# A change to a kernel

A Trainium2 kernel in raw Bass. Each change is traced through the code before it is run; then its result is given, and at the end why.

## The inputs

From the reference program:

~~~python
kernel_name = 'mk_gnn_resnorm_d4_gnn_r16_1fafc5'
~~~

The reference program's inputs, by name, type and shape:

~~~text
x: float32 [3125, 96]
src: int32 [53125]
dst: int32 [53125]
edge_attr_32: float32 [53125, 32]
L1_gnn_W1_msg: float32 [96, 96]
L1_gnn_W1_edge: float32 [32, 96]
L1_gnn_W1_root: float32 [96, 96]
L1_gnn_b1: float32 [96]
L1_gnn_W2_msg: float32 [96, 96]
L1_gnn_W2_edge: float32 [32, 96]
L1_gnn_W2_root: float32 [96, 96]
L1_gnn_b2: float32 [96]
L3_gnn_W1: float32 [96, 96]
L3_gnn_b1: float32 [96]
L3_gnn_gn_weight: float32 [96]
L3_gnn_gn_bias: float32 [96]
L3_gnn_gn_mean_scale: float32 [96]
L3_gnn_W2: float32 [96, 96]
L3_gnn_b2: float32 [96]
~~~

## The kernel

This version passes the check below. Parts that the changes do not touch are left out, as marked.

~~~python
import concourse.bass as bass
from concourse import mybir
from contextlib import ExitStack
F32 = mybir.dt.float32
# ... lines 5 to 11 stand in the diff
N, F, DE, E = 3125, 96, 32, 53125
P = 125
T = N // P
C = E // P
LO = 2048.0
NEG = -3.0e38
MAGIC = 1.5 * 2.0 ** 23
K = 128
W = 25
S = P // W
NW = N // W
WK = -(-E // (NW * K))
WIN = WK * K
HOTW = T * W + 1
ATW = N + 3
BLK = 4
BANK = 512
G = 5
GE = G * P
HB = 5
EPS = 1e-5
class Chain:
    def __init__(self, eng, sem):
        self.eng, self.sem, self.n = eng, sem, 0
    def __call__(self, ins):
        self.n += 1
        ins.then_inc(self.sem, 1)
        self.eng.wait_ge(self.sem, self.n)
def build(nc, x, src, dst, src_cols, ea_t, w, out):
    top = ExitStack()
    with top:
        def keep(name, shape, dt):
            return top.enter_context(nc.sbuf_tensor(name, shape, dt))
        def sem(name):
# ... lines 46 to 141 stand in the diff
    di, si, pv = sb("di", [P, C], I32), sb("si", [P, C], I32), sb("pv", [P, 1], I32)
    ev = sb("ev", [P, C, 3], F32)
    dstf, srcf, pvf = sb("dstf", [P, C], F32), sb("srcf", [P, C], F32), sb("pvf", [P, 1], F32)
    tile16, sub16 = sb("tile16", [P, C], F16), sb("sub16", [P, C], F16)
    tmp, neq = sb("tmp", [P, C], F32), sb("neq", [P, C], F32)
# ... lines 147 to 153 stand in the diff
    before = sb("before", [P, S, NW], F32)
    hist = sb("hist", [P, S], F32)
    pad = sb("pad", [K, 3 * WK], F32)
    ps = st.enter_context(nc.psum_tensor("hist_ps", [128, BANK], F32))
    ps2 = st.enter_context(nc.psum_tensor("start_ps", [128, BANK], F32))
    s_dst, s_src, s_prev, s_iota, s_ch = (sem(f"k_{n}") for n in ("dst", "src", "prev", "iota", "chain"))
    s_ev, s_mask, s_hot, s_hist, s_part, s_start, s_store = (
        sem(f"k_{n}") for n in ("ev", "mask", "hot", "hist", "part", "start", "store"))
    dst_v, src_v = (a.rearrange("(p c) -> p c", p=P) for a in (dst, src))
    ev_flat = c["ev_d"].rearrange("e a -> (e a)")
    with nc.Block() as block:
        @block.sync
# ... lines 166 to 171 stand in the diff
            sp.wait_ge(s_mask, 1)
            sp.dma_start(c["mask_d"].rearrange("o (p c) -> (o p) c", p=P), mask[:, :]).then_inc(s_store, 16)
            sp.wait_ge(s_store, 48)
        @block.scalar
        def _(act):
            act.wait_ge(s_iota, 1)
            with nc.allow_non_contiguous_dma(reason="the last dst of each partition, single values"):
                act.dma_start(pv[1:P, 0:1], dst_v[0:P - 1, C - 1:C]).then_inc(s_prev, 16)
            act.wait_ge(s_prev, 16)
# ... lines 181 to 194 left out
        def _(v):
            ch = Chain(v, s_ch)
            def tile_of(out, a, size):
# ... lines 198 to 204 stand in the diff
            ch(v.scalar_tensor_tensor(tl[:, :], blk[:, :], -float(T), pidx[0:P, :], ALU.mult, ALU.add))
            for b in range(G):
                v.tensor_scalar(same[:, b, :], blk[:, :].to_broadcast([P, S]), float(b), None, ALU.is_equal)
# ... lines 208 to 250 left out
def table_rounds(c, st, tab):
    nc, sem, at, iota, wbase, start_i = c["nc"], c["sem"], c["at"], tab["iota"], tab["wbase"], tab["start_i"]
    def sb(name, shape, dt):
        return st.enter_context(nc.sbuf_tensor(name, shape, dt))
# ... lines 255 to 258 left out
    ps = st.enter_context(nc.psum_tensor("count_ps", [128, 4, 2, BANK], F32))
# ... lines 260 to 264 left out
    with nc.Block() as block:
        def load_windows(eng, mine):
            def load(q, n):
                first = eng.value_load(start_i[0:1, bass.ds(n, 1)], min_val=0, max_val=E)
                eng.dma_start(win[:, bass.ds(n, 1), :, :].rearrange("p o k a -> p (o k a)"),
                              c["ev_d"][bass.ds(first, WIN), :].rearrange("(p k) a -> p (k a)", p=K)).then_inc(s_win[q], 16)
            for q in mine:
                load(q, q)
            with eng.Fori(1, T) as t:
                for q in mine:
                    eng.wait_ge(s_win[q], 16 * t)
                    eng.sem_inc(s_gate, 1)
                    load(q, t * S + q)
        @block.sync
        def _(sp):
# ... lines 280 to 285 stand in the diff
                def mine(a):
                    return win[:, bass.ds(t * S, S), :, a]
                base = bc(wbase[:, bass.ds(t * S, S)], WK)
                v.wait_ge(s_hot, t * S + 1)
                v.tensor_tensor(key[:, :, :], mine(0), base, ALU.subtract)
                v.tensor_tensor(far[:, :, :], mine(2), base, ALU.subtract).then_inc(s_key, 1)
                v.wait_ge(s_key, 5 * t + 1)
                v.tensor_scalar(lkey[:, :, :], far[:, :, :], float(W - 1), None, ALU.subtract).then_inc(s_key, 1)
# ... lines 294 to 300 left out
                for q in range(S):
                    v.wait_ge(s_bank, S * t + q + 1)
                    for k in range(WK):
                        v.tensor_scalar(low[:, q, k, :], iota[:, 0:128], lkey[:, q, k:k + 1], None, ALU.is_equal)
                        last = v.tensor_scalar(hot[:, q, k, :], iota[:, :], key[:, q, k:k + 1], None, ALU.is_equal)
# ... lines 306 to 319 left out
        def _(act):
            with act.Fori(0, T) as t:
                for q in range(S):
                    n = t * S + q
                    act.wait_ge(s_bank, n + (S + 1))
                    where = bass.ds(n * W, W)
                    act.copy(at[:, 0:FIRST // W, where],
                             ps[0:P, slot[q], 0, 0:FIRST].rearrange("p (h d) -> p h d", d=W))
                    act.copy(at[:, FIRST // W:T, where],
                             ps[0:P, slot[q], 1, 0:T * W - FIRST].rearrange("p (h d) -> p h d", d=W)).then_inc(s_flush, 1)
        @block.gpsimd
        def _(pool):
            pool.sem_inc(s_hot, 1)
            pool.sem_inc(s_bank, S)
            pool.sem_inc(s_flush, S)
            load_windows(pool, range(1, S, 2))
def degrees(c):
    nc, sem, at, ident = c["nc"], c["sem"], c["at"], c["ident"]
    with ExitStack() as st:
        def sb(name, shape, dt):
            return st.enter_context(nc.sbuf_tensor(name, shape, dt))
        ones = sb("deg_ones", [P, 2], F16)
        tri, pidx, fidx = sb("tri", [P, P], F32), sb("d_pidx", [P, 1], F32), sb("d_fidx", [P, P], F32)
        one_row = sb("one_row", [1, P], F32)
        deg, loops, y, e, root = (sb(f"d_{n}", [P, T], F32) for n in ("deg", "loops", "y", "e", "root"))
        ps = st.enter_context(nc.psum_tensor("deg_ps", [128, BANK], F32))
        ps2 = st.enter_context(nc.psum_tensor("end_ps", [128, BANK], F32))
        s_one, s_deg, s_ch, s_end, s_iota, s_root = (sem(f"d_{n}") for n in ("one", "deg", "chain", "end", "iota", "root"))
        s_degc, s_sq = sem("d_degc"), sem("d_sq")
        with nc.Block() as block:
            @block.gpsimd
            def _(pool):
                pool.iota(pidx[:, :], pattern=[[0, 1]], base=0, channel_multiplier=1,
                          allow_small_or_imprecise_dtypes=True).then_inc(s_iota, 1)
                pool.iota(fidx[:, :], pattern=[[1, P]], base=0, channel_multiplier=0,
                          allow_small_or_imprecise_dtypes=True).then_inc(s_iota, 1)
            @block.tensor
            def _(pe):
                pe.wait_ge(s_one, 1)
                for t in range(T):
                    for k in range(T):
                        last = pe.matmul(ps[:, t:t + 1], at[:, k, t * P:t * P + 128], ones[:, 0:1],
                                         start=(k == 0), stop=(k == T - 1))
                last.then_inc(s_deg, 1)
                pe.wait_ge(s_degc, 1)
                pe.matmul(ps2[0:P, 0:T], tri[:, :], deg[:, :], start=True, stop=False)
                pe.matmul(ps2[0:P, 0:T], one_row[:, :], c["start_f"][:, :], start=False, stop=True).then_inc(s_end, 1)
            @block.scalar
            def _(act):
                act.wait_ge(s_sq, 1)
                act.activation(root[:, :], loops[:, :], ACT.Sqrt).then_inc(s_root, 1)
            @block.vector
            def _(v):
# ... lines 373 to 380 left out
                v.tensor_scalar(c["has_in"][:, :], deg[:, :], 1.0, None, ALU.min)
                v.tensor_scalar(loops[:, :], deg[:, :], 1.0, None, ALU.add).then_inc(s_sq, 1)
                v.wait_ge(s_sq, 1)
                flat = at[:, :, :].rearrange("p t d -> p (t d)")
# ... lines 385 to 387 left out
                v.wait_ge(s_root, 1)
                ch(v.reciprocal(y[:, :], root[:, :]))
                ch(v.tensor_tensor(e[:, :], y[:, :], y[:, :], ALU.mult))
# ... lines 391 to 453 stand in the diff
                            pe.wait_ge(s_u, n + k)
# ... lines 455 to 634 stand in the diff
        return sems[-1]
    n_it = C // (G * G)
    slot = [q % 2 for q in range(G)]
    ago = [1, 3] + [2] * (G - 2)
# ... lines 639 to 645 stand in the diff
        mk = sb("mask", [F, G, GE], BF16)
        back = sb("back", [P, G, G * F], F32)
        we = sb("we", [128, F], F32)
        msg = st.enter_context(nc.psum_tensor(f"{tag}_msg", [128, 2, 2, BANK], F32))
        tr = st.enter_context(nc.psum_tensor(f"{tag}_tr", [128, 2, BANK], F32))
        s_w, s_init, s_idx, s_msg, s_scan, s_half, s_tr, s_back, s_gate = (
            sem(f"{tag}_{n}") for n in ("w", "init", "idx", "msg", "scan", "half", "tr", "back", "gate"))
        s_gat, s_ea, s_mk, s_st = ([sem(f"{tag}_{n}{q}") for q in range(G)] for n in ("gat", "ea", "mk", "st"))
        scan_v = c["scan_d"].rearrange("(g j p) f -> g p j f", j=G, p=P)
        with nc.Block() as block:
# ... lines 656 to 686 left out
            def _(pe):
                def messages(i, q):
                    n = i * G + q
                    pe.wait_ge(s_scan, n + (G + 1 - ago[q]))
                    pe.wait_ge(s_ea[q], 16 * i + 16)
                    pe.wait_ge(s_gat[q], 16 * G * i + 16 * G)
# ... lines 693 to 699 stand in the diff
                    n = i * G + q
                    pe.wait_ge(s_back, n + (G + 1 - ago[q]))
                    pe.wait_ge(s_scan, n + (G + 1))
                    for j in range(G):
                        last = pe.transpose(tr[0:P, slot[q], j * F:(j + 1) * F], comb[0:F, q, j * P:(j + 1) * P],
                                            ident[0:F, 0:F])
                    last.then_inc(s_tr, 1)
                pe.wait_ge(s_w, 32)
# ... lines 708 to 735 left out
            def _(act):
                with act.Fori(0, n_it) as i:
                    for q in range(G):
                        n = i * G + q
                        act.wait_ge(s_st[q], 16 * i + 16)
                        act.wait_ge(s_tr, n + (G + 1))
                        act.copy(back[:, q, :], tr[0:P, slot[q], 0:G * F]).then_inc(s_back, 1)
                        act.wait_ge(s_back, n + (G + 1))
                        act.dma_start(scan_v[bass.ds(n, 1), :, :, :].rearrange("o p j f -> (o p) j f"),
                                      back[:, q, :].rearrange("p (j f) -> p j f", f=F)).then_inc(s_st[q], 16)
                for q in range(G):
# ... lines 747 to 775 stand in the diff
            "gn_scale": "L3_gnn_gn_mean_scale", "g_W2": "L3_gnn_W2", "g_b2": "L3_gnn_b2"}
def kernel(**inputs):
# ... lines 778 to 781 left out
    src = np.asarray(inputs["src"])
# ... lines 783 to 797 left out
~~~

## The check

Each version is built for the chip and then run in the instruction-level simulator with its race detector on. The run must end, and the outputs must be finite and agree with the reference within bounds. A version can fail by a data race, a semaphore race, a deadlock, NaN or inf, wrong values, a read of memory that it has not written, or a refusal by the build. The simulator fills memory that was never written with NaN and refuses most reads of bytes that still belong to an earlier tile. The race detector takes semaphore waits and drains, with what follows from them, as order. Queue order serves between TensorE's matmuls and transposes, except in the row-tile case below; on another engine it does not order a compute instruction's write after an earlier compute instruction's read, whatever the distance. It also counts as data races, when nothing orders them, two engines on one PSUM bank and 32-partition quadrant, reads included; two matmuls from different row tiles of one tiling mode into one bank and quadrant; and two Pool instructions in which different Q7 cores both read or both write the same 16 partitions, the cores being counted from each operand's start partition. A wait on an engine's compute instruction covers its earlier compute instructions. Most reads of SBUF or PSUM bytes last written under another tensor's name are refused, padding included.

## Change 1, to the kernel above

~~~diff
--- before.py
+++ after.py
@@ -5,7 +5,6 @@
 F16 = mybir.dt.float16
 BF16 = mybir.dt.bfloat16
 I32 = mybir.dt.int32
-I16 = mybir.dt.int16
 ALU = mybir.AluOpType
 ACT = mybir.ActivationFunctionType
 X_AXIS = mybir.AxisListType.X
@@ -46,96 +45,61 @@
             return top.enter_context(nc.semaphore(name))
         at = keep("counts", [P, T, ATW], F16)
         ident = keep("ident", [128, 128], F32)
+        ident16 = keep("ident16", [P, 2, P], F16)
         dinv = keep("dinv", [P, T], F32)
+        dinv_lo = keep("dinv_lo", [P, T], F32)
         dsqrt = keep("dsqrt", [P, T], F32)
         has_in = keep("has_in", [P, T], F32)
         end_idx = keep("end_idx", [P, T], I32)
         start_f = keep("start_f", [1, T], F32)
         ev_d = nc.dram_tensor("edge_values", (E + WIN, 3), F32).ap()
         mask_d = nc.dram_tensor("segment_mask", (1, E), BF16).ap()
-        y_d = nc.dram_tensor("messages", (N, F), F32).ap()
-        x_d = nc.dram_tensor("x_parked", (N, F), F32).ap()
+        y_d = nc.dram_tensor("messages", (N, 2 * F), F16).ap()
         root_d = nc.dram_tensor("root_parked", (N, F), F32).ap()
         scan_d = nc.dram_tensor("running_max", (E, F), F32).ap()
-        ctx = dict(nc=nc, sem=sem, at=at, ident=ident, dinv=dinv, dsqrt=dsqrt, has_in=has_in,
-                   end_idx=end_idx, start_f=start_f, ev_d=ev_d, mask_d=mask_d, y_d=y_d, x_d=x_d,
+        ctx = dict(nc=nc, sem=sem, at=at, ident=ident, ident16=ident16, dinv=dinv, dinv_lo=dinv_lo, dsqrt=dsqrt, has_in=has_in,
+                   end_idx=end_idx, start_f=start_f, ev_d=ev_d, mask_d=mask_d, y_d=y_d,
                    root_d=root_d, scan_d=scan_d, w=w)
-        build_counts(ctx, src, dst)
+        xs = keep("x_state", [P, T, F], F32)
+        ctx["x_loaded"] = x_loaded = sem("x_loaded")
+        build_counts(ctx, src, dst, xs, x)
         degrees(ctx)
         with ExitStack() as st:
-            xs = st.enter_context(nc.sbuf_tensor("x_state", [P, T, F], F32))
-            load_nodes(ctx, "x0", xs, x)
-            with ExitStack() as s2:
-                hs = hop_state(ctx, s2, "l0")
-                hop_prepare(ctx, "l0p", hs, xs, 1.0, 0.0)
-                hops(ctx, "l0h", hs, 1, True)
-                hop_result(ctx, "l0r", hs, hs["uf"], None)
-                layer_norm(ctx, "l0n", xs, hs["uf"], hs["xa"])
-            with ExitStack() as s2:
-                y1 = s2.enter_context(nc.sbuf_tensor("l1_y", [P, T, F], F32))
-                node_product(ctx, "c1w", xs, y1, "W1_msg", "W1_root", "b1")
-            store_nodes(ctx, "parkx", xs, x_d)
+            hs = hop_state(ctx, st, "l0")
+            hops(ctx, "l0", hs, xs, 1.0, 0.0, 0, 2, norm=xs)
+        node_product(ctx, "c1w", xs, "W1_msg", "W1_root", "b1")
         edge_conv(ctx, "c1", src_cols, ea_t, "W1_edge")
         with ExitStack() as st:
             c1 = st.enter_context(nc.sbuf_tensor("c1", [P, T, F], F32))
-            conv_result(ctx, "c1r", c1)
-            y2 = st.enter_context(nc.sbuf_tensor("l2_y", [P, T, F], F32))
-            node_product(ctx, "c2w", c1, y2, "W2_msg", "W2_root", "b2")
+            conv_result(ctx, "c1r", c1, None)
+            node_product(ctx, "c2w", c1, "W2_msg", "W2_root", "b2")
         edge_conv(ctx, "c2", src_cols, ea_t, "W2_edge")
         with ExitStack() as st:
-            xs = st.enter_context(nc.sbuf_tensor("x_state2", [P, T, F], F32))
-            with ExitStack() as s2:
-                c2 = s2.enter_context(nc.sbuf_tensor("c2", [P, T, F], F32))
-                sc = s2.enter_context(nc.sbuf_tensor("c2s", [P, T, F], F32))
-                conv_result(ctx, "c2r", c2)
-                load_nodes(ctx, "x1", xs, x_d)
-                layer_norm(ctx, "l1n", xs, c2, sc)
+            c2 = st.enter_context(nc.sbuf_tensor("c2", [P, T, F], F32))
+            conv_result(ctx, "c2r", c2, xs)
+        with ExitStack() as st:
             hs = hop_state(ctx, st, "l2")
-            hop_prepare(ctx, "l2p", hs, xs, 0.9, 0.1)
-            hops(ctx, "l2h", hs, 8, True)
-            hop_result(ctx, "l2r", hs, hs["uf"], None)
-            layer_norm(ctx, "l2n", xs, hs["uf"], hs["xa"])
             h = hs["uf"]
-            node_product(ctx, "g1w", xs, h, "g_W1", None, None)
-            hop_prepare(ctx, "g1p", hs, h, 1.0, 0.0)
-            hops(ctx, "g1h", hs, 1, False)
-            hop_result(ctx, "g1r", hs, h, "g_b1")
-            graph_norm(ctx, "gn", h, hs["xa"])
-            node_product(ctx, "g2w", h, h, "g_W2", None, None)
-            hop_prepare(ctx, "g2p", hs, h, 1.0, 0.0)
-            hops(ctx, "g2h", hs, 1, False)
-            hop_result(ctx, "g2r", hs, h, "g_b2")
-            layer_norm(ctx, "l3n", xs, h, hs["xa"])
-            store_nodes(ctx, "out", xs, out)
+            hops(ctx, "l2", hs, xs, 0.9, 0.1, 7, 2, norm=xs)
+            node_product(ctx, "g1w", xs, "g_W1", hs=hs)
+            hops(ctx, "g1", hs, h, 1.0, 0.0, 0, 1, bias="g_b1")
+            node_product(ctx, "g2w", h, "g_W2", hs=hs, graph_norm=True)
+            hops(ctx, "g2", hs, h, 1.0, 0.0, 0, 1, bias="g_b2", norm=xs, out=out)
 def bc(ap, n):
     return ap.unsqueeze(2).to_broadcast([ap.shape[0], ap.shape[1], n])
 def node_view(dram):
     return dram.rearrange("(t p) f -> p t f", p=P)
-def load_nodes(c, tag, sb, dram):
-    s = c["sem"](f"{tag}_ld")
-    with c["nc"].Block() as block:
-        @block.sync
-        def _(sp):
-            sp.dma_start(sb[:, :, :], node_view(dram)).then_inc(s, 16)
-            sp.wait_ge(s, 16)
-def store_nodes(c, tag, sb, dram):
-    s = c["sem"](f"{tag}_st")
-    with c["nc"].Block() as block:
-        @block.sync
-        def _(sp):
-            sp.dma_start(node_view(dram), sb[:, :, :]).then_inc(s, 16)
-            sp.wait_ge(s, 16)
-def build_counts(c, src, dst):
+def build_counts(c, src, dst, xs, x):
     nc = c["nc"]
     with ExitStack() as st:
         def sb(name, shape, dt):
             return st.enter_context(nc.sbuf_tensor(name, shape, dt))
-        tab = dict(iota=sb("iota", [K, HOTW], I16), wbase=sb("wbase", [K, NW], F32), start_i=sb("start_i", [1, NW], I32))
+        tab = dict(iota=sb("iota", [K, HOTW], F16), wbase=sb("wbase", [K, NW], F32), start_i=sb("start_i", [1, NW], I32))
         with ExitStack() as s1:
-            edge_values(c, s1, src, dst, tab)
+            edge_values(c, s1, src, dst, tab, xs, x)
         with ExitStack() as s1:
             table_rounds(c, s1, tab)
-def edge_values(c, st, src, dst, tab):
+def edge_values(c, st, src, dst, tab, xs, x):
     nc, sem, ident = c["nc"], c["sem"], c["ident"]
     def sb(name, shape, dt):
         return st.enter_context(nc.sbuf_tensor(name, shape, dt))
@@ -147,7 +111,9 @@
     mask = sb("mask", [P, C], BF16)
     pidx, fidx = sb("pidx", [K, 1], F32), sb("fidx", [K, K], F32)
     i25 = sb("i25", [P, T], F16)
-    hot_t, hot_s = sb("hot_tile", [P, C, T], F16), sb("hot_sub", [P, C, S], F16)
+    flat = c["at"][:, :, :].rearrange("p t d -> p (t d)")
+    hot_t = flat[:, 0:C * T].rearrange("p (c t) -> p c t", t=T)
+    hot_s = flat[:, C * T + 1:C * (T + S) + 1].rearrange("p (c s) -> p c s", s=S)
     same = sb("same", [P, G, S], F32)
     part, pair = sb("part", [P, G], F32), sb("pair", [P, G, S], F32)
     blk, tl, bin_no = sb("blk", [P, 1], F32), sb("tl", [P, 1], F32), sb("bin_no", [P, S], F32)
@@ -166,6 +132,7 @@
         def _(sp):
             sp.dma_start(di[:, :], dst_v).then_inc(s_dst, 16)
             sp.dma_start(si[:, :], src_v).then_inc(s_src, 16)
+            sp.dma_start(xs[:, :, :], node_view(x)).then_inc(c["x_loaded"], 16)
             sp.wait_ge(s_ev, 1)
             sp.dma_start(ev_flat[0:3 * E].rearrange("(p c) -> p c", p=P), ev[:, :, :].rearrange("p c a -> p (c a)")).then_inc(s_store, 16)
             sp.dma_start(ev_flat[3 * E:3 * (E + WIN)].rearrange("(p c) -> p c", p=K), pad[:, :]).then_inc(s_store, 16)
@@ -198,7 +165,6 @@
                 ch(v.tensor_scalar(out, a, float(size // 2), 1.0 / size, ALU.subtract, ALU.mult))
                 ch(v.tensor_scalar(out, out, MAGIC, MAGIC, ALU.add, ALU.subtract))
             v.memset(pad[:, :], -1.0)
-            v.memset(c["at"][:, :, N:ATW], 0.0)
             v.wait_ge(s_iota, 4)
             v.tensor_scalar(ident[:, :], fidx[:, :], pidx[:, :], None, ALU.is_equal)
             tile_of(blk[:, :], pidx[0:P, :], T)
@@ -280,6 +246,7 @@
             load_windows(sp, range(0, S, 2))
         @block.vector
         def _(v):
+            v.memset(at[:, :, N:ATW], 0.0)
             with v.Fori(0, T) as t:
                 for q in range(S):
                     v.wait_ge(s_win[q], 16 * t + 16)
@@ -391,63 +358,93 @@
                 ch(v.tensor_tensor(e[:, :], e[:, :], loops[:, :], ALU.mult))
                 ch(v.tensor_scalar(e[:, :], e[:, :], -0.5, 1.5, ALU.mult, ALU.add))
                 ch(v.tensor_tensor(c["dinv"][:, :], y[:, :], e[:, :], ALU.mult))
+                v.tensor_scalar(c["dinv_lo"][:, :], c["dinv"][:, :], LO, None, ALU.mult)
+                v.tensor_copy(c["ident16"][:, 0, :], ident[0:P, 0:P])
+                v.tensor_scalar(c["ident16"][:, 1, :], ident[0:P, 0:P], 1.0 / LO, None, ALU.mult)
                 v.scalar_tensor_tensor(c["dsqrt"][:, :], loops[:, :], 1.0 / LO, c["dinv"][:, :], ALU.mult, ALU.mult)
                 v.wait_ge(s_end, 1)
                 ch(v.tensor_scalar(e[:, :], ps2[0:P, 0:T], 1.0, 0.0, ALU.subtract, ALU.max))
                 v.tensor_copy(c["end_idx"][:, :], e[:, :])
+def row_vector(c, name, n):
+    return c["w"][name].rearrange("(o f) -> o f", o=1).to_broadcast([n, F])
 def hop_state(c, st, tag):
     nc = c["nc"]
     def sb(name, shape, dt):
         return st.enter_context(nc.sbuf_tensor(f"{tag}_{name}", shape, dt))
+    wide = sb("wide", [P, N], F32)
     return dict(u=[sb("u0", [P, T, 2 * F], F16), sb("u1", [P, T, 2 * F], F16)], uf=sb("uf", [P, T, F], F32),
-                xa=sb("xa", [P, T, F], F32), clo=sb("clo", [P, HB, F], F32),
+                wide=wide, xa=wide[:, 0:T * F].rearrange("p (t f) -> p t f", f=F), clo=sb("clo", [P, HB, F], F32),
                 cf=sb("cf", [P, T], F32), cl=sb("cl", [P, T], F32))
-def hop_prepare(c, tag, h, xs, keep, teleport):
-    nc, sem, dinv = c["nc"], c["sem"], c["dinv"]
-    s_ch, s_hi, s_uf = sem(f"{tag}_ch"), sem(f"{tag}_hi"), sem(f"{tag}_uf")
-    uf, xa, u = h["uf"], h["xa"], h["u"][0]
-    with nc.Block() as block:
-        @block.vector
-        def _(v):
-            ch = Chain(v, s_ch)
-            ch(v.tensor_tensor(uf[:, :, :], xs[:, :, :], bc(dinv[:, :], F), ALU.mult))
-            ch(v.tensor_scalar(uf[:, :, :], uf[:, :, :], LO, None, ALU.mult))
-            v.sem_inc(s_uf, 1)
-            v.tensor_scalar(xa[:, :, :], uf[:, :, :], teleport, None, ALU.mult)
-            ch(v.scalar_tensor_tensor(h["cf"][:, :], dinv[:, :], LO * keep, dinv[:, :], ALU.mult, ALU.mult))
-            v.tensor_scalar(h["cl"][:, :], h["cf"][:, :], 1.0 / LO, None, ALU.mult)
-            v.wait_ge(s_hi, 1)
-            v.scalar_tensor_tensor(u[:, :, F:2 * F], u[:, :, 0:F], -LO, uf[:, :, :], ALU.mult, ALU.add)
-        @block.scalar
-        def _(act):
-            act.wait_ge(s_uf, 1)
-            act.activation(u[:, :, 0:F], uf[:, :, :], ACT.Copy, scale=1.0 / LO).then_inc(s_hi, 1)
-def hops(c, tag, h, pairs, two):
+class RowNorm:
+    def __init__(self, c, st, tag, xs, sq, n=G):
+        self.c, self.xs, self.n = c, xs, n
+        nc = c["nc"]
+        self.sq = sq
+        self.mean, self.var, self.y, self.e = (
+            st.enter_context(nc.sbuf_tensor(f"{tag}_{k}", [P, n], F32)) for k in ("mean", "var", "y", "e"))
+        self.s_mid, self.s_sq, self.s_var, self.s_root = (c["sem"](f"{tag}_{k}") for k in ("mid", "sq", "var", "root"))
+        self.groups = 0
+    def vector(self, v, ch, g, h):
+        x = self.xs[:, g * self.n:(g + 1) * self.n, :]
+        sq = self.sq
+        mean, var, y, e = (a[:, :] for a in (self.mean, self.var, self.y, self.e))
+        ch(v.tensor_tensor(x, x, h, ALU.add))
+        ch(v.reduce_sum(mean, x, X_AXIS))
+        ch(v.tensor_scalar(mean, mean, 1.0 / F, None, ALU.mult))
+        v.tensor_tensor(x, x, bc(mean, F), ALU.subtract).then_inc(self.s_mid, 1)
+        v.wait_ge(self.s_sq, g + 1)
+        ch(v.reduce_sum(var, sq, X_AXIS))
+        v.tensor_scalar(var, var, 1.0 / F, EPS, ALU.mult, ALU.add).then_inc(self.s_var, 1)
+        v.wait_ge(self.s_root, g + 1)
+        ch(v.reciprocal(y, y))
+        newton(v, ch, y, e, var)
+        return v.tensor_tensor(x, x, bc(y, F), ALU.mult)
+    def scalar(self, act, g):
+        act.wait_ge(self.s_mid, g + 1)
+        act.activation(self.sq, self.xs[:, g * self.n:(g + 1) * self.n, :], ACT.Square).then_inc(self.s_sq, 1)
+        act.wait_ge(self.s_var, g + 1)
+        act.activation(self.y[:, :], self.var[:, :], ACT.Sqrt).then_inc(self.s_root, 1)
+def newton(v, ch, y, e, d):
+    ch(v.tensor_tensor(e, y, y, ALU.mult))
+    ch(v.tensor_tensor(e, e, d, ALU.mult))
+    ch(v.tensor_scalar(e, e, -0.5, 1.5, ALU.mult, ALU.add))
+    ch(v.tensor_tensor(y, y, e, ALU.mult))
+def hops(c, tag, h, x0, keep, teleport, pairs, tail, norm=None, bias=None, out=None):
     nc, sem, at = c["nc"], c["sem"], c["at"]
     u, uf, xa, clo, cf, cl = (h[n] for n in ("u", "uf", "xa", "clo", "cf", "cl"))
-    n_hop = 2 if two else 1
-    step = n_hop * T
+    NG = T // G
     with ExitStack() as st:
         ps = st.enter_context(nc.psum_tensor(f"{tag}_ps", [128, HB, BANK], F32))
+        s_ch, s_pre, s_prehi, s_b = (sem(f"{tag}_{n}") for n in ("ch", "pre", "prehi", "b"))
         s_pe, s_clo, s_w, s_uf, s_hi, s_u = (sem(f"{tag}_{n}") for n in ("pe", "clo", "w", "uf", "hi", "u"))
-        def loop(eng, one):
-            if pairs == 1:
-                for hop in range(n_hop):
-                    for t in range(T):
-                        one(hop, t, hop * T + t + 1)
-            else:
+        s_out, s_stored = sem(f"{tag}_out"), sem(f"{tag}_stored")
+        rn = RowNorm(c, st, f"{tag}_n", norm, u[tail % 2][:, 0:G, :].bitcast(F32)) if norm is not None else None
+        b_sb = st.enter_context(nc.sbuf_tensor(f"{tag}_bias", [P, F], F32)) if bias else None
+        def program(eng, one):
+            if pairs:
                 with eng.Fori(0, pairs) as i:
-                    for hop in range(n_hop):
+                    for hop in range(2):
                         for t in range(T):
-                            one(hop, t, i * step + (hop * T + t + 1))
+                            one(hop, t, i * (2 * T) + (hop * T + t + 1), False)
+            for hop in range(tail):
+                for t in range(T):
+                    one(hop, t, (2 * pairs + hop) * T + t + 1, hop == tail - 1)
         with nc.Block() as block:
             @block.gpsimd
             def _(pool):
-                pool.sem_inc(s_u, T)
                 pool.sem_inc(s_w, HB)
+            @block.sync
+            def _(sp):
+                if bias:
+                    sp.dma_start(b_sb[:, :], row_vector(c, bias, P)).then_inc(s_b, 16)
+                if out is not None:
+                    for g in range(NG):
+                        sp.wait_ge(s_out, g + 1)
+                        sp.dma_start(node_view(out)[:, g * G:(g + 1) * G, :], norm[:, g * G:(g + 1) * G, :]).then_inc(s_stored, 16)
+                    sp.wait_ge(s_stored, 16 * NG)
             @block.tensor
             def _(pe):
-                def one(hop, t, n):
+                def one(hop, t, n, last_hop):
                     pe.wait_ge(s_w, n)
                     for k in range(T):
                         if t == 0:
@@ -455,180 +452,204 @@
                         last = pe.matmul(ps[:, t % HB, 0:2 * F], at[:, k, t * P:t * P + 128], u[hop][:, k, :],
                                          start=(k == 0), stop=(k == T - 1))
                     last.then_inc(s_pe, 1)
-                loop(pe, one)
+                program(pe, one)
             @block.scalar
             def _(act):
-                def one(hop, t, n):
+                for g in range(NG):
+                    gs = slice(g * G, (g + 1) * G)
+                    act.wait_ge(s_pre, g + 1)
+                    act.activation(u[0][:, gs, 0:F], uf[:, gs, :], ACT.Copy, scale=1.0 / LO).then_inc(s_prehi, 1)
+                    act.activation(xa[:, gs, :], uf[:, gs, :], ACT.Copy, scale=teleport).then_inc(s_prehi, 1)
+                def one(hop, t, n, last_hop):
                     b = t % HB
                     act.wait_ge(s_pe, n)
                     act.wait_ge(s_w, n)
                     act.activation(clo[:, b, :], ps[0:P, b, F:2 * F], ACT.Copy, scale=cl[:, t:t + 1]).then_inc(s_clo, 1)
-                    act.wait_ge(s_uf, n)
-                    act.activation(u[(hop + 1) % 2][:, t, 0:F], uf[:, t, :], ACT.Copy, scale=1.0 / LO).then_inc(s_hi, 1)
-                loop(act, one)
-            @block.vector
-            def _(v):
-                def one(hop, t, n):
-                    b = t % HB
-                    v.wait_ge(s_clo, n)
-                    high = v.scalar_tensor_tensor(uf[:, t, :], ps[0:P, b, 0:F], cf[:, t:t + 1], clo[:, b, :],
-                                                  ALU.mult, ALU.add)
-                    high.then_inc(s_w, 1)
-                    v.wait_ge(s_w, n + HB)
-                    v.tensor_tensor(uf[:, t, :], uf[:, t, :], xa[:, t, :], ALU.add).then_inc(s_uf, 1)
-                    v.wait_ge(s_hi, n)
-                    v.scalar_tensor_tensor(u[(hop + 1) % 2][:, t, F:2 * F], u[(hop + 1) % 2][:, t, 0:F], -LO,
-                                           uf[:, t, :], ALU.mult, ALU.add).then_inc(s_u, 1)
-                loop(v, one)
-def hop_result(c, tag, h, res, bias):
-    nc, sem = c["nc"], c["sem"]
-    with ExitStack() as st:
-        s_ch, s_b = sem(f"{tag}_ch"), sem(f"{tag}_b")
-        b = st.enter_context(nc.sbuf_tensor(f"{tag}_bias", [P, F], F32)) if bias else None
-        with nc.Block() as block:
-            if bias:
-                @block.sync
-                def _(sp):
-                    sp.dma_start(b[:, :], c["w"][bias].rearrange("(o f) -> o f", o=1).to_broadcast([P, F])).then_inc(s_b, 16)
+                    if not last_hop:
+                        act.wait_ge(s_uf, n)
+                        act.activation(u[(hop + 1) % 2][:, t, 0:F], uf[:, t, :], ACT.Copy, scale=1.0 / LO).then_inc(s_hi, 1)
+                    elif rn and t % G == G - 1:
+                        rn.scalar(act, t // G)
+                program(act, one)
             @block.vector
             def _(v):
                 ch = Chain(v, s_ch)
-                ch(v.tensor_tensor(res[:, :, :], h["uf"][:, :, :], bc(c["dsqrt"][:, :], F), ALU.mult))
+                dinv = c["dinv"]
+                ch(v.scalar_tensor_tensor(cf[:, :], dinv[:, :], LO * keep, dinv[:, :], ALU.mult, ALU.mult))
+                ch(v.tensor_scalar(cl[:, :], cf[:, :], 1.0 / LO, None, ALU.mult))
+                for g in range(NG):
+                    gs = slice(g * G, (g + 1) * G)
+                    v.tensor_tensor(uf[:, gs, :], x0[:, gs, :], bc(c["dinv_lo"][:, gs], F), ALU.mult).then_inc(s_pre, 1)
+                for g in range(NG):
+                    gs = slice(g * G, (g + 1) * G)
+                    v.wait_ge(s_prehi, 2 * g + 1)
+                    v.scalar_tensor_tensor(u[0][:, gs, F:2 * F], u[0][:, gs, 0:F], -LO, uf[:, gs, :],
+                                           ALU.mult, ALU.add).then_inc(s_u, G)
+                v.wait_ge(s_prehi, 2 * NG)
                 if bias:
                     v.wait_ge(s_b, 16)
-                    v.tensor_tensor(res[:, :, :], res[:, :, :], b[:, :].unsqueeze(1).to_broadcast([P, T, F]), ALU.add)
-def rsqrt_steps(c, v, ch, act_sem, root_sem, var, y, e):
-    v.sem_inc(act_sem, 1)
-    v.wait_ge(root_sem, 1)
-    ch(v.reciprocal(y, y))
-    ch(v.tensor_tensor(e, y, y, ALU.mult))
-    ch(v.tensor_tensor(e, e, var, ALU.mult))
-    ch(v.tensor_scalar(e, e, -0.5, 1.5, ALU.mult, ALU.add))
-    ch(v.tensor_tensor(y, y, e, ALU.mult))
-def layer_norm(c, tag, xs, h, scr):
-    nc, sem = c["nc"], c["sem"]
+                def finish(g):
+                    gs = slice(g * G, (g + 1) * G)
+                    ch(v.tensor_tensor(uf[:, gs, :], uf[:, gs, :], bc(c["dsqrt"][:, gs], F), ALU.mult))
+                    if bias:
+                        ch(v.tensor_tensor(uf[:, gs, :], uf[:, gs, :], b_sb[:, :].unsqueeze(1).to_broadcast([P, G, F]), ALU.add))
+                    if rn:
+                        rn.vector(v, ch, g, uf[:, gs, :]).then_inc(s_out, 1)
+                def one(hop, t, n, last_hop):
+                    b = t % HB
+                    v.wait_ge(s_clo, n)
+                    v.scalar_tensor_tensor(uf[:, t, :], ps[0:P, b, 0:F], cf[:, t:t + 1], clo[:, b, :],
+                                           ALU.mult, ALU.add).then_inc(s_w, 1)
+                    v.wait_ge(s_w, n + HB)
+                    v.tensor_tensor(uf[:, t, :], uf[:, t, :], xa[:, t, :], ALU.add).then_inc(s_uf, 1)
+                    if not last_hop:
+                        v.wait_ge(s_hi, n)
+                        v.scalar_tensor_tensor(u[(hop + 1) % 2][:, t, F:2 * F], u[(hop + 1) % 2][:, t, 0:F], -LO,
+                                               uf[:, t, :], ALU.mult, ALU.add).then_inc(s_u, 1)
+                    elif t % G == G - 1:
+                        v.wait_ge(s_uf, n)
+                        finish(t // G)
+                program(v, one)
+def node_product(c, tag, xs, w1, w2=None, bias=None, hs=None, graph_norm=False):
+    nc, sem, ident = c["nc"], c["sem"], c["ident"]
+    m = 2 * F if w2 else F
+    per = 2 if w2 else G
+    turns = [range(i, min(i + BLK, T)) for i in range(0, T, BLK)]
+    batches = [range(i, min(i + per, T)) for i in range(0, T, per)]
+    kk = F + 1 if w2 else F
     with ExitStack() as st:
-        mean, var, y, e = (st.enter_context(nc.sbuf_tensor(f"{tag}_{n}", [P, T], F32)) for n in ("mean", "var", "y", "e"))
-        s_ch, s_var, s_root = sem(f"{tag}_ch"), sem(f"{tag}_var"), sem(f"{tag}_root")
+        def sb(name, shape, dt=F32):
+            return st.enter_context(nc.sbuf_tensor(f"{tag}_{name}", shape, dt))
+        wc = sb("w", [kk, m])
+        xt = sb("xt", [kk, N]) if w2 else hs["wide"][0:F, :]
+        y = sb("y", [P, T, 2 * F], F16) if w2 else hs["uf"]
+        root = sb("root", [P, T, F]) if w2 else None
+        par = sb("par", [F, 3]) if graph_norm else None
+        part = sb("part", [F, 2 * len(turns)]) if graph_norm else None
+        col = sb("col", [F, 8]) if graph_norm else None
+        junk = hs["u"][0] if graph_norm else None
+        pt = st.enter_context(nc.psum_tensor(f"{tag}_pt", [128, 3, BANK], F32))
+        py = st.enter_context(nc.psum_tensor(f"{tag}_py", [128, 4, BANK], F32))
+        s_w, s_scaled, s_t, s_c, s_y, s_hi, s_o, s_st, s_ch, s_n, s_m = (
+            sem(f"{tag}_{n}") for n in ("w", "scaled", "t", "c", "y", "hi", "o", "st", "ch", "n", "m"))
+        n_w = 16 * (1 + 2 * bool(w2) + 3 * graph_norm)
+        NT, NB = len(turns), len(batches)
+        def of(r, width):
+            b = r.start // per
+            return py[0:P, b % 4, 0:len(r) * m].rearrange("p (t f) -> p t f", f=m)[:, :, width]
         with nc.Block() as block:
+            @block.sync
+            def _(sp):
+                sp.dma_start(wc[0:F, 0:F], c["w"][w1]).then_inc(s_w, 16)
+                if graph_norm:
+                    with nc.allow_non_contiguous_dma(reason="vectors of F values, one to a partition"):
+                        for i, name in enumerate(("gn_weight", "gn_bias", "gn_scale")):
+                            sp.dma_start(par[:, i:i + 1], c["w"][name].rearrange("(f o) -> f o", o=1)).then_inc(s_w, 16)
+                if w2:
+                    sp.dma_start(wc[0:F, F:m], c["w"][w2]).then_inc(s_w, 16)
+                    sp.dma_start(wc[F:kk, F:m], c["w"][bias].rearrange("(o f) -> o f", o=1)).then_inc(s_w, 16)
+                    yv, rv = node_view(c["y_d"]), node_view(c["root_d"])
+                    cuts = [0, 8, 16, 24, T]
+                    for a, b in zip(cuts, cuts[1:]):
+                        sp.wait_ge(s_o, -(-b // per))
+                        sp.dma_start(yv[:, a:b, :], y[:, a:b, :]).then_inc(s_st, 16)
+                    sp.dma_start(rv, root[:, :, :]).then_inc(s_st, 16)
+                    sp.wait_ge(s_st, 16 * len(cuts))
+            @block.tensor
+            def _(pe):
+                def turn(i):
+                    if i >= 3:
+                        pe.wait_ge(s_c, i - 2)
+                    for t in turns[i]:
+                        last = pe.transpose(pt[0:F, i % 3, (t % BLK) * P:(t % BLK + 1) * P], xs[:, t, :], ident[0:P, 0:P])
+                    last.then_inc(s_t, 1)
+                for i in range(NT if graph_norm else 2):
+                    turn(i)
+                pe.wait_ge(s_w, n_w)
+                if w2:
+                    pe.wait_ge(s_scaled, 3)
+                if graph_norm:
+                    pe.wait_ge(s_n, NT + 1)
+                done = NT if graph_norm else 2
+                for b, r in enumerate(batches):
+                    while done < NT and r.stop > (done - 1) * BLK:
+                        turn(done)
+                        done += 1
+                    if not graph_norm:
+                        pe.wait_ge(s_c, (r.stop - 1) // BLK + 1)
+                    if b >= 4:
+                        pe.wait_ge(s_o, b - 3)
+                    for j, t in enumerate(r):
+                        last = pe.matmul(py[0:P, b % 4, j * m:(j + 1) * m], xt[:, t * P:(t + 1) * P], wc[:, :],
+                                         start=True, stop=True)
+                    last.then_inc(s_y, 1)
             @block.scalar
             def _(act):
-                act.wait_ge(s_var, 1)
-                act.activation(y[:, :], var[:, :], ACT.Sqrt).then_inc(s_root, 1)
+                def copy(i):
+                    r = turns[i]
+                    act.wait_ge(s_t, i + 1)
+                    a = dict(accum_out=part[:, i:i + 1]) if graph_norm else {}
+                    act.activation(xt[0:F, r.start * P:r.stop * P], pt[0:F, i % 3, 0:len(r) * P], ACT.Copy, **a).then_inc(s_c, 1)
+                if graph_norm:
+                    for i in range(NT):
+                        copy(i)
+                    act.wait_ge(s_m, 1)
+                    for i, r in enumerate(turns):
+                        act.activation(junk[0:F, :, :].rearrange("p t f -> p (t f)")[:, r.start * P:r.stop * P],
+                                       xt[0:F, r.start * P:r.stop * P], ACT.Square, bias=col[:, 0:1],
+                                       accum_out=part[:, NT + i:NT + i + 1]).then_inc(s_n, 1)
+                    act.wait_ge(s_m, 2)
+                    act.activation(col[:, 2:3], col[:, 1:2], ACT.Sqrt).then_inc(s_m, 1)
+                    act.wait_ge(s_m, 4)
+                    act.activation(xt[0:F, :], xt[0:F, :], ACT.Relu, bias=col[:, 5:6], scale=col[:, 4:5]).then_inc(s_n, 1)
+                elif not w2:
+                    for i in range(NT):
+                        copy(i)
+                if w2:
+                    done = 0
+                    for b, r in enumerate(batches):
+                        while done < NT and r.stop + 2 * per > done * BLK:
+                            copy(done)
+                            done += 1
+                        act.wait_ge(s_y, b + 1)
+                        act.activation(y[:, r.start:r.stop, 0:F], of(r, slice(0, F)), ACT.Copy, scale=1.0 / LO).then_inc(s_hi, 1)
+            @block.gpsimd
+            def _(pool):
+                if w2:
+                    pool.memset(xt[F:kk, :], 1.0).then_inc(s_scaled, 1)
+                    pool.memset(wc[F:kk, 0:F], 0.0).then_inc(s_scaled, 1)
             @block.vector
             def _(v):
                 ch = Chain(v, s_ch)
-                ch(v.tensor_tensor(xs[:, :, :], xs[:, :, :], h[:, :, :], ALU.add))
-                ch(v.reduce_sum(mean[:, :], xs[:, :, :], X_AXIS))
-                ch(v.tensor_scalar(mean[:, :], mean[:, :], 1.0 / F, None, ALU.mult))
-                ch(v.tensor_tensor(xs[:, :, :], xs[:, :, :], bc(mean[:, :], F), ALU.subtract))
-                ch(v.tensor_tensor(scr[:, :, :], xs[:, :, :], xs[:, :, :], ALU.mult))
-                ch(v.reduce_sum(var[:, :], scr[:, :, :], X_AXIS))
-                ch(v.tensor_scalar(var[:, :], var[:, :], 1.0 / F, EPS, ALU.mult, ALU.add))
-                rsqrt_steps(c, v, ch, s_var, s_root, var[:, :], y[:, :], e[:, :])
-                v.tensor_tensor(xs[:, :, :], xs[:, :, :], bc(y[:, :], F), ALU.mult)
-def graph_norm(c, tag, h, scr):
-    nc, sem = c["nc"], c["sem"]
-    with ExitStack() as st:
-        def sb(name, shape):
-            return st.enter_context(nc.sbuf_tensor(f"{tag}_{name}", shape, F32))
-        wt, bi, ms = sb("wt", [P, F]), sb("bi", [P, F]), sb("ms", [P, F])
-        s1, var, y, e, ones = sb("s1", [P, F]), sb("var", [P, F]), sb("y", [P, F]), sb("e", [P, F]), sb("ones", [P, P])
-        ps = st.enter_context(nc.psum_tensor(f"{tag}_ps", [128, 2, BANK], F32))
-        s_w, s_ch, s_part, s_sum, s_var, s_root = (sem(f"{tag}_{n}") for n in ("w", "ch", "part", "sum", "var", "root"))
-        def rows(ap):
-            return ap.unsqueeze(1).to_broadcast([P, T, F])
-        with nc.Block() as block:
-            @block.sync
-            def _(sp):
-                for sbuf, name in ((wt, "gn_weight"), (bi, "gn_bias"), (ms, "gn_scale")):
-                    sp.dma_start(sbuf[:, :], c["w"][name].rearrange("(o f) -> o f", o=1).to_broadcast([P, F])).then_inc(s_w, 16)
-            @block.tensor
-            def _(pe):
-                for i in range(2):
-                    pe.wait_ge(s_part, i + 1)
-                    pe.matmul(ps[0:P, i, 0:F], ones[:, :], s1[:, :], start=True, stop=True).then_inc(s_sum, 1)
-            @block.scalar
-            def _(act):
-                act.wait_ge(s_var, 1)
-                act.activation(y[:, :], var[:, :], ACT.Sqrt).then_inc(s_root, 1)
-            @block.vector
-            def _(v):
-                ch = Chain(v, s_ch)
-                v.memset(ones[:, :], 1.0)
-                ch(v.reduce_sum(s1[:, :], h[:, :, :].rearrange("p t f -> p f t"), X_AXIS))
-                v.sem_inc(s_part, 1)
-                v.wait_ge(s_sum, 1)
-                v.wait_ge(s_w, 48)
-                ch(v.scalar_tensor_tensor(e[:, :], ps[0:P, 0, 0:F], 1.0 / N, ms[:, :], ALU.mult, ALU.mult))
-                ch(v.tensor_tensor(h[:, :, :], h[:, :, :], rows(e[:, :]), ALU.subtract))
-                ch(v.tensor_tensor(scr[:, :, :], h[:, :, :], h[:, :, :], ALU.mult))
-                ch(v.reduce_sum(s1[:, :], scr[:, :, :].rearrange("p t f -> p f t"), X_AXIS))
-                v.sem_inc(s_part, 1)
-                v.wait_ge(s_sum, 2)
-                ch(v.tensor_scalar(var[:, :], ps[0:P, 1, 0:F], 1.0 / N, EPS, ALU.mult, ALU.add))
-                rsqrt_steps(c, v, ch, s_var, s_root, var[:, :], y[:, :], e[:, :])
-                ch(v.tensor_tensor(y[:, :], y[:, :], wt[:, :], ALU.mult))
-                ch(v.tensor_tensor(h[:, :, :], h[:, :, :], rows(y[:, :]), ALU.mult))
-                ch(v.tensor_tensor(h[:, :, :], h[:, :, :], rows(bi[:, :]), ALU.add))
-                v.tensor_scalar(h[:, :, :], h[:, :, :], 0.0, None, ALU.max)
-def node_product(c, tag, xs, y, w1, w2, bias):
-    nc, sem, ident = c["nc"], c["sem"], c["ident"]
-    m = 2 * F if w2 else F
-    with ExitStack() as st:
-        def sb(name, shape):
-            return st.enter_context(nc.sbuf_tensor(f"{tag}_{name}", shape, F32))
-        wc = sb("w", [F, m])
-        xt = sb("xt", [F, 2, 128])
-        bi = sb("bi", [P, F]) if w2 else None
-        root = sb("root", [P, T, F]) if w2 else None
-        pt = st.enter_context(nc.psum_tensor(f"{tag}_pt", [128, 2, BANK], F32))
-        py = st.enter_context(nc.psum_tensor(f"{tag}_py", [128, 2, BANK], F32))
-        s_w, s_t, s_c, s_y, s_o, s_st = (sem(f"{tag}_{n}") for n in ("w", "t", "c", "y", "o", "st"))
-        with nc.Block() as block:
-            @block.sync
-            def _(sp):
-                sp.dma_start(wc[:, 0:F], c["w"][w1]).then_inc(s_w, 16)
                 if w2:
-                    sp.dma_start(wc[:, F:m], c["w"][w2]).then_inc(s_w, 16)
-                    sp.dma_start(bi[:, :], c["w"][bias].rearrange("(o f) -> o f", o=1).to_broadcast([P, F])).then_inc(s_w, 16)
-                    sp.wait_ge(s_o, T)
-                    sp.dma_start(node_view(c["y_d"]), y[:, :, :]).then_inc(s_st, 16)
-                    sp.dma_start(node_view(c["root_d"]), root[:, :, :]).then_inc(s_st, 16)
-                    sp.wait_ge(s_st, 32)
-            @block.tensor
-            def _(pe):
-                def turn(t):
-                    if t >= 2:
-                        pe.wait_ge(s_c, t - 1)
-                    pe.transpose(pt[0:F, t % 2, 0:P], xs[:, t, :], ident[0:P, 0:P]).then_inc(s_t, 1)
-                turn(0)
-                pe.wait_ge(s_w, 48 if w2 else 16)
-                for t in range(T):
-                    if t + 1 < T:
-                        turn(t + 1)
-                    pe.wait_ge(s_c, t + 1)
-                    if t >= 2:
-                        pe.wait_ge(s_o, t - 1)
-                    pe.matmul(py[0:P, t % 2, 0:m], xt[:, t % 2, 0:P], wc[:, :], start=True, stop=True).then_inc(s_y, 1)
-            @block.scalar
-            def _(act):
-                for t in range(T):
-                    act.wait_ge(s_t, t + 1)
-                    if t >= 2:
-                        act.wait_ge(s_y, t - 1)
-                    act.copy(xt[:, t % 2, 0:P], pt[0:F, t % 2, 0:P]).then_inc(s_c, 1)
-            @block.vector
-            def _(v):
-                for t in range(T):
-                    v.wait_ge(s_y, t + 1)
+                    v.wait_ge(s_w, n_w)
+                    v.tensor_scalar(wc[0:F, 0:F], wc[0:F, 0:F], LO, None, ALU.mult).then_inc(s_scaled, 1)
+                if graph_norm:
+                    v.wait_ge(s_w, n_w)
+                    v.wait_ge(s_c, NT)
+                    ch(v.reduce_sum(col[:, 1:2], part[:, 0:NT], X_AXIS))
+                    v.scalar_tensor_tensor(col[:, 0:1], col[:, 1:2], -1.0 / N, par[:, 2:3], ALU.mult, ALU.mult).then_inc(s_m, 1)
+                    v.wait_ge(s_m, 1)
+                    v.wait_ge(s_n, NT)
+                    ch(v.reduce_sum(col[:, 1:2], part[:, NT:2 * NT], X_AXIS))
+                    ch(v.tensor_scalar(col[:, 1:2], col[:, 1:2], 1.0 / N, EPS, ALU.mult, ALU.add))
+                    v.sem_inc(s_m, 1)
+                    v.wait_ge(s_m, 3)
+                    ch(v.reciprocal(col[:, 3:4], col[:, 2:3]))
+                    newton(v, ch, col[:, 3:4], col[:, 6:7], col[:, 1:2])
+                    ch(v.tensor_tensor(col[:, 4:5], col[:, 3:4], par[:, 0:1], ALU.mult))
+                    v.scalar_tensor_tensor(col[:, 5:6], col[:, 0:1], col[:, 4:5], par[:, 1:2], ALU.mult, ALU.add).then_inc(s_m, 1)
+                for b, r in enumerate(batches):
                     if w2:
-                        if t == 0:
-                            v.wait_ge(s_w, 48)
-                        v.tensor_tensor(root[:, t, :], py[0:P, t % 2, F:m], bi[:, :], ALU.add)
-                    v.tensor_copy(y[:, t, :], py[0:P, t % 2, 0:F]).then_inc(s_o, 1)
+                        v.wait_ge(s_hi, b + 1)
+                        v.scalar_tensor_tensor(y[:, r.start:r.stop, F:m], y[:, r.start:r.stop, 0:F], -LO, of(r, slice(0, F)),
+                                               ALU.mult, ALU.add)
+                        v.tensor_copy(root[:, r.start:r.stop, :], of(r, slice(F, m))).then_inc(s_o, 1)
+                    else:
+                        v.wait_ge(s_y, b + 1)
+                        v.tensor_copy(y[:, r.start:r.stop, :], of(r, slice(0, F))).then_inc(s_o, 1)
 def edge_conv(c, tag, src_cols, ea_t, w_edge):
-    nc, ident = c["nc"], c["ident"]
+    nc, ident, ident16 = c["nc"], c["ident"], c["ident16"]
     sems = []
     def sem(name):
         sems.append(nc.alloc_semaphore(name=name))
@@ -639,7 +660,7 @@
     with ExitStack() as st:
         def sb(name, shape, dt):
             return st.enter_context(nc.sbuf_tensor(f"{tag}_{name}", shape, dt))
-        gat = sb("gathered", [P, G, G, F], F32)
+        gat = sb("gathered", [P, G, G, 2 * F], F16)
         idx_all = sb("idx_all", [P, C + G * G], I32)
         idx = sb("idx", [P, G, G], I32)
         comb = sb("scan_and_attr", [128, G, GE], F32)
@@ -693,7 +714,8 @@
                     for j in range(G):
                         b, o = divmod(j, BLK)
                         at = msg[0:F, slot[q], b, o * P:(o + 1) * P]
-                        pe.matmul(at, gat[:, q, j, :], ident[0:P, 0:P], start=True, stop=False)
+                        pe.matmul(at, gat[:, q, j, 0:F], ident16[:, 0, :], start=True, stop=False)
+                        pe.matmul(at, gat[:, q, j, F:2 * F], ident16[:, 1, :], start=False, stop=False)
                         last = pe.matmul(at, we[F:128, :], comb[F:128, q, j * P:(j + 1) * P], start=False, stop=True)
                     last.then_inc(s_msg, 1)
                 def turn_back(i, q):
@@ -747,29 +769,43 @@
                     act.wait_ge(s_st[q], 16 * n_it + 16)
     nc.clear_and_free_semaphores(sems)
     nc.all_engine_barrier()
-def conv_result(c, tag, res):
+def conv_result(c, tag, res, norm):
     nc, sem = c["nc"], c["sem"]
     with ExitStack() as st:
         root = st.enter_context(nc.sbuf_tensor(f"{tag}_root", [P, T, F], F32))
-        s_g, s_r, s_ch = sem(f"{tag}_g"), sem(f"{tag}_r"), sem(f"{tag}_ch")
+        s_g = [sem(f"{tag}_g{g}") for g in range(T // G)]
+        s_r, s_ch = sem(f"{tag}_r"), sem(f"{tag}_ch")
+        rn = None
+        if norm is not None:
+            sq = st.enter_context(nc.sbuf_tensor(f"{tag}_sq", [P, G, F], F32))
+            rn = RowNorm(c, st, f"{tag}_n", norm, sq[:, :, :])
         with nc.Block() as block:
             @block.gpsimd
             def _(pool):
                 for t in range(T):
                     pool.indirect_dma_start(out=res[:, t, :], out_offset=None, in_=c["scan_d"],
                                             in_offset=bass.IndirectOffsetOnAxis(ap=c["end_idx"][:, t:t + 1], axis=0),
-                                            ).then_inc(s_g, 16)
+                                            ).then_inc(s_g[t // G], 16)
             @block.sync
             def _(sp):
                 sp.dma_start(root[:, :, :], node_view(c["root_d"])).then_inc(s_r, 16)
+            @block.scalar
+            def _(act):
+                if rn:
+                    for g in range(T // G):
+                        rn.scalar(act, g)
             @block.vector
             def _(v):
                 ch = Chain(v, s_ch)
                 v.wait_ge(s_r, 16)
-                v.wait_ge(s_g, 16 * T)
-                ch(v.tensor_tensor(res[:, :, :], res[:, :, :], bc(c["has_in"][:, :], F), ALU.mult))
-                ch(v.tensor_tensor(root[:, :, :], root[:, :, :], res[:, :, :], ALU.add))
-                v.scalar_tensor_tensor(res[:, :, :], root[:, :, :], 0.01, root[:, :, :], ALU.mult, ALU.max)
+                for g in range(T // G):
+                    gs = slice(g * G, (g + 1) * G)
+                    v.wait_ge(s_g[g], 16 * G)
+                    ch(v.tensor_tensor(res[:, gs, :], res[:, gs, :], bc(c["has_in"][:, gs], F), ALU.mult))
+                    ch(v.tensor_tensor(root[:, gs, :], root[:, gs, :], res[:, gs, :], ALU.add))
+                    ch(v.scalar_tensor_tensor(res[:, gs, :], root[:, gs, :], 0.01, root[:, gs, :], ALU.mult, ALU.max))
+                    if rn:
+                        rn.vector(v, ch, g, res[:, gs, :])
 _WEIGHTS = {"W1_msg": "L1_gnn_W1_msg", "W1_edge": "L1_gnn_W1_edge", "W1_root": "L1_gnn_W1_root", "b1": "L1_gnn_b1",
             "W2_msg": "L1_gnn_W2_msg", "W2_edge": "L1_gnn_W2_edge", "W2_root": "L1_gnn_W2_root", "b2": "L1_gnn_b2",
             "g_W1": "L3_gnn_W1", "g_b1": "L3_gnn_b1", "gn_weight": "L3_gnn_gn_weight", "gn_bias": "L3_gnn_gn_bias",
~~~

### Trace

1. Hunks, in order.
- I16 is dropped.
- `build`: `ident16`, `dinv_lo` and kept `x_state` are added, `y_d` becomes F16 `[N, 2F]`, and `x_d`, `load_nodes` and `store_nodes` go. Semaphore `x_loaded` is new.
- `edge_values`: `hot_t`/`hot_s` become views of `counts`. The load of x is issued here on sync. The memset of `at[:, :, N:ATW]` moves to `table_rounds`, and in `build_counts` `iota` becomes F16.
- `degrees` writes `dinv_lo` and `ident16`.
- `hops` absorbs prepare, result and norm, with `RowNorm` and `newton` as helpers.
- `node_product` is rewritten, with graph norm inside.
- `edge_conv` takes F16 gathers and two message matmuls.
- `conv_result` works per group of five.

2. Do the views fit? C=425, T=25, S=5: `hot_t` is elements 0..10624, `hot_s` 10626..12750, and `at` has 25*3128=78200. `hot_s` begins at byte 21252, a multiple of 2. The same tensor name holds the bytes. `act.copy` in `table_rounds` writes columns 0..3124 of every row, and `v.memset(at[:, :, N:ATW], 0.0)` writes 3125..3127, so `t=24` in `degrees` reads 3000..3127 fully written.

3. F16 `iota` holds 0..625, exact below 2048. The iota call itself is left out.

4. Space, in bytes per partition. Kept: 156400 + 512 + 500 + 5*100 + 100 + 9600 = 167612. `hop_state`: 3*9600 + 12500 + 1920 + 200 = 43420, sum 211032. The `g2` norm tensors and bias add 80+384, giving 211496; `g2w` adds 384+12+56+32, giving 211516. Against about 208 KiB, 32-byte rounding of some twenty tensors (about 300) still fits. `c2w`: 167612+9600+768+12500+9600+9600 = 209680. `edge_conv`: 167612+40234 = 207846. PSUM: five banks in `hops`, 3+4 in `node_product`. Space closes.

5. `hops`, opening. `s_pre` g+1 lets ACT write hi and xa. ACT's order of increments makes `2 * g + 1` mean hi of group g. The lo write adds G to `s_u`; PE at t=0 waits `n + k`, 1..25, met by 5, 10, ..., 25. The Trainium skill speaks of compute semaphores incremented by 1, with no stated refusal of 5 on an engine instruction; this remains a small uncertainty. `cl` reaches ACT through the Chain wait before `s_pre`.

6. `hops`, body. Tile n waits `s_w >= n`, with pool's 5 in front, so bank (n-1)%5 has been read by VectorE. `s_clo` separates the ACT read of a bank from the VectorE read. l2: 7 pairs + 2 = 16 hops, last n = 400. Hop h writes `u[1-h]` only after `s_pe` of hop h, which covers the earlier reads by PE. Rewriting `uf[t]` follows `s_clo`, PE, and PE's waits on all `s_u`. These are ordered.

7. `RowNorm`. Scratch is `u[tail % 2]`: for tail 2 it is u0 while the last hop reads u1; for tail 1 it is u1 while the hop reads u0. `[P,5,192]` F16 bitcasts to `[P,5,96]` F32. The loop x-subtract, `s_mid`, Square, `s_sq`, `s_var`, `s_root` orders mean, var, y and sq for the next group. Last group g=4 at t=24 waits `s_uf` n first. The output DMA waits `s_out` g+1, and the end waits 16*5.

8. `node_product`, two weights. b=0: ACT copies turns 0 and 1, PE needs `s_c` 1. b=2: PE issues turn 2 before its `s_c` 2 wait, and ACT copies it. b=10: turn 6 waits `s_c` 4, which is already reached. Bank b%4 is reused after `s_o` b-3. `s_scaled` 3 needs all three writers, and `s_w` is 48. Stores: four plus root, waited to 80. No cycle appears.

9. One weight, and graph norm. Batches stop at 5, 10, 15, 20, 25 and need `s_c` 2, 3, 4, 5, 7; ACT copies without waiting on products. Graph norm: `s_m` goes 1 (v), 2 (v), 3 (ACT), 4 (v), each waited before the next; Relu in place follows `s_m` 4, after the Squares through `s_n` 7. PE waits `s_n` 8 before products overwrite `uf`, and the transposes are done by then. The bias col0*col4 + gn_bias is algebraically right.

10. `edge_conv`: PSUM receives hi*1 + lo/2048 + edge term, started once per 125 columns. y's lo is LO*msg - LO*hi, which matches. In `conv_result`, each group has its own semaphore waited to 80.

11. Semaphores: roughly 155 held by the end, while `edge_conv` frees its 29.

12. Load of x. The removed `load_nodes` held `sp.wait_ge(s, 16)`. The new load is `sp.dma_start(xs[:, :, :], node_view(x)).then_inc(c["x_loaded"], 16)`. Which line waits on it? The name is new, so unchanged left-out lines cannot use it. Added lines show it in `ctx["x_loaded"] = x_loaded = sem("x_loaded")` and on the DMA alone. In `hops` l0, VectorE runs `v.tensor_tensor(uf[:, gs, :], x0[:, gs, :], ...)` after only the chain of cf and cl. No wait stands there.

13. Could something else order it? Sync later waits `s_store` 48, which counts other transfers issued behind this one. The Trainium skill's DMA page says completion is not FIFO per issuing engine and that only the full 16 means all data landed. Block ends synchronise engines, and the printed lines give no drain of that transfer. The data will long have arrived in time, so values look right, yet no wait on the load's own count stands between the write by DMA and the VectorE read of `x_state` (and the later in-place write by `RowNorm`).

14. Weighing: every other place closes on a wait or a count. On every schedule no wait on the load's own count stands between its write and the read, with values probably sound. The forecast is a data race on `x_state`, first met at the opening of the l0 `hops`. The doubt is whether the detector credits the later same-queue `s_store` wait.

Verdict before the run: it fails with a data race (chance of passing: 24 in 100).

### Result

The version failed with a semaphore race.

~~~text
SemaphoreRace: The program ends on core 0 but no engine of the core is ordered after these semaphore increments. Wait for each on core 0 before the program ends (a plain Pool drain also waits for Pool's own DMAs):
  semaphore $100 x_loaded: SP (I-54) (incremented it to 16)
~~~

## Trying a fix

Step 12 found it: SP's load of x (I-54) raises `x_loaded`, semaphore $100, to 16, and nobody waits for it. A full wait is missing; SP's tail in `edge_values`, beside `sp.wait_ge(s_store, 48)`, supplies it before the block ends and any reader.

~~~diff
--- before.py
+++ after.py
@@ -140,4 +140,5 @@
             sp.dma_start(c["mask_d"].rearrange("o (p c) -> (o p) c", p=P), mask[:, :]).then_inc(s_store, 16)
             sp.wait_ge(s_store, 48)
+            sp.wait_ge(c["x_loaded"], 16)
         @block.scalar
         def _(act):
~~~

One DMA raises `x_loaded` to exactly 16, so the new wait ends. The end of the `edge_values` block then orders the landed `x_state` before the l0 reads and `RowNorm` writes, as the removed `load_nodes` relied on. No space or semaphore is added, and the load keeps its early issue. The remaining risk is a wrong value in the rewritten stages that the first message hid; the printed waits there appear to close. Chance of passing: 86 in 100.

The patched version passed the check.

The pass confirms that the missing wait was the only fault the check met; the patched version was not run on a chip. The patch cures the fault: the load's own count is now waited for before the program ends. A wait on VectorE in the l0 `hops`, ahead of `x0`, would be another place, not run. That the block's end passes the order on is likely, not printed.

## Why change 1 failed

The rule that decides the case comes from the message: a DMA's increment must have some engine of the core ordered after it before the program ends. Before the change, `sp.wait_ge(s, 16)` in `load_nodes` stood behind each load of x.

For a chip, the Trainium skill's DMA page says that only the full 16 means all data landed, and that the order of issue promises no order of completion. No wait on the load's own count stood before the read. The page also says that a semaphore write lands only after the earlier writes of its own DMA engine, so the later stores that `s_store` counts may cover the load on a chip where they run on all of its engines. A wrong value is unlikely and not run.

The trace in hindsight. Steps 12 and 13 found the real line and the missing wait. The slip is the class, in step 14. It went from the write and read of `x_state`, with no wait on the load's own count between them, to a data race as the first report, without asking what an increment that nobody awaits means in itself. That increment is left unordered at the end on every schedule, whatever the read does. The check lists a semaphore race beside a data race, and that was the nearer match. The message names no memory pair. Step 13 is right that `s_store` counts other transfers and that the order of issue is not an order of completion.

To carry over. When a change moves a DMA and gives it a new semaphore, search for a wait on that name; if there is none, and nothing else orders an engine after the increment before the program ends (for Pool's own DMAs a plain Pool drain does), expect the increment itself to be reported as a semaphore race, besides asking who reads the data.
